# A change to a kernel

A Trainium2 kernel in Tile for eight cores. Each change is traced through the code before it is run; then its result is given, and at the end why.

## The inputs

From the reference program:

~~~python
kernel_name = 'mk_decoder_preln_d1_seqx_r4_81d2ee'
~~~

The reference program's inputs, by name, type and shape, before any split over the cores:

~~~text
x: bfloat16 [4, 512, 512]
ctx_2048: bfloat16 [4, 512, 512]
L0_attn_q_w: bfloat16 [512, 512]
L0_attn_q_b: bfloat16 [512]
L0_attn_k_w: bfloat16 [512, 512]
L0_attn_k_b: bfloat16 [512]
L0_attn_v_w: bfloat16 [512, 512]
L0_attn_v_b: bfloat16 [512]
L0_attn_o_w: bfloat16 [512, 512]
L0_attn_o_b: bfloat16 [512]
L0_ffn_W_up: bfloat16 [512, 512]
L0_ffn_W_down: bfloat16 [512, 512]
L0_ffn_W_gate: bfloat16 [8, 512]
L0_ffn_W_expert: bfloat16 [512, 512]
~~~

## The kernel

This version passes the check below.

~~~python
import numpy as np
import concourse.bass as bass
from concourse import mybir
from concourse.masks import make_identity
from concourse.kernels.custom_comms.operand import get_peer_info
from concourse.libnrt import ArmIdentity
from concourse.replica_groups import get_hbm_peer
BF = mybir.dt.bfloat16
F32 = mybir.dt.float32
AF = mybir.ActivationFunctionType
ALU = mybir.AluOpType
PAIR = ("core_a", "core_b")
SC = 32 ** -0.5
OWN0, OWN1, KA, KB = 0, 1, 2, 3
def input_shard_spec():
    return {"x": (PAIR, None, None), "ctx_2048": (PAIR, None, None)}
def kernel(tc, ins, outs):
    nc = tc.nc
    x, cx, out = ins["x"], ins["ctx_2048"], outs[0]
    W = {k: ins["L0_attn_%s_w" % k] for k in "qkvo"}
    Bi = {k: ins["L0_attn_%s_b" % k] for k in "qkvo"}
    gtab = np.zeros((2, 128, 2), np.float32)
    gtab[0, :, 1] = 1.0
    gtab[1, :, 0] = 1.0
    gate_dram = nc.inline_tensor(gtab, name="gate_table")
    with (
        tc.sbuf_pool(name="sb", bufs=1) as sb,
        tc.sbuf_pool(name="wk", bufs=2) as wk,
        tc.psum_pool(name="ps", bufs=2) as ps,
    ):
        xin = sb.tile([128, 2, 512], BF, name="xin")
        cin = sb.tile([128, 4, 512], BF, name="cin")
        wn = {}
        for k in ("k", "q", "v", "o", "up", "dn", "ex"):
            wn[k] = sb.tile([128, 4, 512], BF, name="wn_" + k)
        wg = sb.tile([8, 512], BF, name="wg")
        qb = sb.tile([128, 4], BF, name="qb")
        kb = sb.tile([128, 4], BF, name="kb")
        vb = sb.tile([128, 512], BF, name="vb")
        ob = sb.tile([1, 512], BF, name="ob")
        gates = sb.tile([128, 2], F32, name="gates")
        zero = sb.tile([128, 512], BF, name="zero")
        nc.vector.memset(zero[:], 0.0)
        ones = sb.tile([1, 128], BF, name="ones")
        nc.vector.memset(ones[:], 1.0)
        def wload(eng, k, src, n=1):
            v = src[:, :].rearrange("(g p) f -> p g f", p=128)
            s = 4 // n
            for i in range(n):
                eng.dma_start(out=wn[k][:, i * s:(i + 1) * s, :], in_=v[:, i * s:(i + 1) * s, :])
        pid0 = nc.sync.partition_id()
        hs = pid0 % 2
        offs = [hs * 128, 384 - hs * 128, 128 - hs * 128, 256 - hs * 256]
        wk_v = W["k"][:, :].rearrange("(g p) f -> p g f", p=128)
        nc.scalar.dma_start(out=wn["k"][:, 0:2, :], in_=wk_v[:, 0:2, :])
        for p in range(2):
            nc.sync.dma_start(out=xin[:, p, :], in_=x[0, bass.ds(offs[p], 128), :])
        nc.scalar.dma_start(out=wn["k"][:, 2:4, :], in_=wk_v[:, 2:4, :])
        wload(nc.sync, "q", W["q"], 2)
        warm = sb.tile([1, 1], F32, name="warm")
        nc.scalar.activation(warm[:], zero[0:1, 0:1], AF.Exp)
        wload(nc.sync, "v", W["v"])
        nc.sync.dma_start(out=kb[:], in_=Bi["k"][:].rearrange("(g p) -> p g", p=128))
        nc.sync.dma_start(out=qb[:], in_=Bi["q"][:].rearrange("(g p) -> p g", p=128))
        nc.sync.dma_start(out=vb[:], in_=Bi["v"][:].partition_broadcast(128))
        nc.sync.dma_start(out=gates[:], in_=gate_dram[bass.ds(hs, 1), :, :].rearrange("a p c -> (a p) c"))
        wload(nc.sync, "o", W["o"])
        nc.sync.dma_start(out=ob[:], in_=Bi["o"][:].rearrange("(a f) -> a f", a=1))
        for p in range(4):
            nc.sync.dma_start(out=cin[:, p, :], in_=cx[0, bass.ds(offs[p], 128), :])
        def late_loads():
            for k in ("up", "dn", "ex"):
                nc.gpsimd.memset(wn[k][0:1, 0, 0:1], 0.0)
            wload(nc.sync, "up", ins["L0_ffn_W_up"])
            wload(nc.sync, "dn", ins["L0_ffn_W_down"])
            wload(nc.sync, "ex", ins["L0_ffn_W_expert"])
            nc.sync.dma_start(out=wg[:], in_=ins["L0_ffn_W_gate"][:, :])
        ident = sb.tile([128, 128], BF, name="ident")
        make_identity(nc, ident[:])
        mb = sb.tile([128, 2, 128], BF, name="mb")
        nc.gpsimd.memset(mb[:], 0.0)
        nc.gpsimd.affine_select(mb[:], mb[:], [[0, 2], [1, 128]], ALU.is_ge, -1e30, base=0, channel_multiplier=-1)
        mhalf = sb.tile([128, 1], F32, name="mhalf")
        nc.gpsimd.memset(mhalf[:], -0.5)
        vaug = sb.tile([128, 2, 16, 33], BF, name="vaug")
        vaugR = sb.tile([128, 2, 16, 33], BF, name="vaugR")
        caug = sb.tile([128, 4, 16, 33], BF, name="caug")
        nc.gpsimd.memset(vaug[:, :, :, 32:33], 1.0)
        nc.gpsimd.memset(caug[:, :, :, 32:33], 1.0)
        vbg = sb.tile([128, 2, 16, 33], BF, name="vbg")
        cag = sb.tile([128, 16, 33], BF, name="cag")
        cbg = sb.tile([128, 16, 33], BF, name="cbg")
        hv = nc.vector.partition_id() % 2
        qsel_off = 128 - hv * 128
        early = sb.tile([1, 1], BF, name="early")
        nc.vector.tensor_copy(early[:], zero[0:1, bass.ds(qsel_off, 1)])
        def stats(parts, st=None):
            mv = wk.tile([128, 2], F32, name="mv", bufs=4)
            if st is None:
                st = wk.tile([128, len(parts), 6], F32, name="st%d" % len(parts), bufs=4)
                for i, s in enumerate(parts):
                    nc.vector.bn_stats(out=st[:, i, :], in_=s)
            nc.vector.bn_aggr(out=mv[:], in_=st[:].rearrange("p a b -> p (a b)"))
            ve = wk.tile([128, 1], F32, name="ve", bufs=4)
            nc.vector.tensor_scalar(ve[:], mv[:, 1:2], 1e-5, None, ALU.add)
            rs = wk.tile([128, 1], F32, name="rs", bufs=4)
            nc.gpsimd.tensor_tensor(rs[:], ve[:], mhalf[:], ALU.pow)
            return mv, rs
        def dummy(dst, n=1):
            for i in range(n):
                nc.tensor.matmul(dst, zero[:, 0:128], zero[:])
        def transpose4(dst, srcs, eng, tag="m", nd=0):
            t = ps.tile([128, 4, 128], BF, name=tag)
            for i, s in enumerate(srcs):
                nc.tensor.transpose(t[:, i, :], s, ident[:])
            if eng == "act":
                nc.scalar.copy(dst, t[:])
            else:
                nc.vector.tensor_copy(dst, t[:])
        def chunks(ap):
            return [ap[:, c * 128:(c + 1) * 128] for c in range(4)]
        wT = {k: sb.tile([128, 4, 512], BF, name="wT_" + k) for k in ("k", "q", "v", "o", "up", "dn")}
        def wtrans(k, g, eng):
            transpose4(wT[k][:, :, g * 128:(g + 1) * 128], chunks(wn[k][:, g, :]), eng)
        def wtrans2(k, a, eng, tag):
            t = ps.tile([128, 2, 4, 128], BF, name=tag)
            for g in range(2):
                for c in range(4):
                    nc.tensor.transpose(t[:, g, c, :], wn[k][:, 2 * a + g, c * 128:(c + 1) * 128], ident[:])
            dst = wT[k][:].rearrange("p c (g o) -> p g c o", g=4)[:, 2 * a:2 * a + 2]
            if eng == "act":
                nc.scalar.copy(dst, t[:])
            else:
                nc.vector.tensor_copy(dst, t[:])
        def trans16(dst, src, engs):
            t = ps.tile([128, 4, 4, 128], BF, name="s")
            for g in range(4):
                for c in range(4):
                    nc.tensor.transpose(t[:, g, c, :], src[:, g, c * 128:(c + 1) * 128], ident[:])
            for a in range(2):
                d = dst.rearrange("p c (g o) -> p g c o", g=4)[:, 2 * a:2 * a + 2]
                if engs[a] == "act":
                    nc.scalar.copy(d, t[:, 2 * a:2 * a + 2])
                else:
                    nc.vector.tensor_copy(d, t[:, 2 * a:2 * a + 2])
        xT = sb.tile([128, 4, 256], BF, name="xT")
        KT = sb.tile([128, 4, 256], BF, name="KT")
        KTR = sb.tile([128, 4, 256], BF, name="KTR")
        KTB = sb.tile([128, 4, 128], BF, name="KTB")
        QT = sb.tile([128, 4, 256], BF, name="QT")
        QS = sb.tile([128, 4, 128], BF, name="QS")
        cT = sb.tile([128, 4, 512], BF, name="cT")
        x2T = sb.tile([128, 4, 256], BF, name="x2T")
        def four(blocks, gp, rp, diag, nd, sel=False, pre=None):
            s = ps.tile([128, 2, 512], F32, name="s")
            dummy(s[:, 0, :], nd)
            if pre:
                pre()
            sv = s[:].rearrange("p i (g t q) -> p i g t q", g=2, t=2)
            for i in range(2):
                if not sel:
                    nc.tensor.matmul(sv[:, i, :, diag, :], ident[:], mb[:], start=True, stop=True)
            for gi in range(2):
                g = 2 * gp + gi
                for t, (K, q) in enumerate(blocks):
                    for i in range(2):
                        rr = slice(32 * (2 * rp + i), 32 * (2 * rp + i) + 32)
                        nc.tensor.matmul(sv[:, i, gi, t, :], K(rr, g), q(rr, g), start=sel, stop=True, skip_group_check=not sel)
            pt = wk.tile([128, 4, 2, 128], BF, name="p1", bufs=8)
            nc.scalar.activation(pt[:], s[:].rearrange("p i (g t q) -> p (i g) t q", g=2, t=2), AF.Exp, scale=SC)
            return pt
        def blk(tile, p):
            return lambda rr, g: tile[rr, g, p * 128:p * 128 + 128]
        def s1(gp, rp, nd=0):
            return four(((blk(KT, 0), blk(QT, 0)), (blk(KTB, 0), blk(QS, 0))), gp, rp, 0, nd)
        def s2(gp, rp, nd=0):
            return four(((blk(KT, 0), blk(QT, 1)), (blk(KT, 1), blk(QT, 1))), gp, rp, 1, nd, True)
        def s3(gp, rp, nd=0, pre=None):
            return four(((blk(cT, 0), blk(x2T, 0)), (blk(cT, KA), blk(x2T, 0))), gp, rp, 0, nd, pre=pre)
        def s5(rp, nd=0):
            s = ps.tile([128, 2, 512], F32, name="s")
            dummy(s[:, 0, :], nd)
            for g in range(4):
                for i in range(2):
                    rr = slice(32 * (2 * rp + i), 32 * (2 * rp + i) + 32)
                    nc.tensor.matmul(s[:, i, g * 128:g * 128 + 128], KTR[rr, g, 0:128], QT[rr, g, 128:256])
            pt = wk.tile([128, 8, 128], BF, name="p5")
            nc.scalar.activation(pt[:], s[:].rearrange("p i (g q) -> p (i g) q", g=4), AF.Exp, scale=SC)
            return pt
        def s4(g, rp, nd=0, pre=None):
            s = ps.tile([128, 2, 512], F32, name="s")
            dummy(s[:, 0, :], nd)
            if pre:
                pre()
            for i in range(2):
                nc.tensor.matmul(s[:, i, 128:256], ident[:], mb[:, 0, :], start=True, stop=True)
            for p in range(4):
                for i in range(2):
                    rr = slice(32 * (2 * rp + i), 32 * (2 * rp + i) + 32)
                    nc.tensor.matmul(s[:, i, p * 128:p * 128 + 128], cT[rr, g, p * 128:p * 128 + 128], x2T[rr, g, 128:256], start=False, stop=True, skip_group_check=True)
            pt = wk.tile([128, 2, 4, 128], BF, name="p4", bufs=8)
            nc.scalar.activation(pt[:].rearrange("p i t q -> p i (t q)"), s[:], AF.Exp, scale=SC)
            return pt
        def pv_mm(h0, nh, terms):
            acc = ps.tile([128, 512], F32, name="pv")
            av = acc[:, 0:nh * 33].rearrange("p (h d) -> p h d", d=33)
            for hi in range(nh):
                lst = terms(h0 + hi)
                for n, (l, rh) in enumerate(lst):
                    nc.tensor.matmul(av[:, hi, :], l, rh, start=n == 0, stop=n == len(lst) - 1)
            rl = wk.tile([128, nh, 1], F32, name="rl%d" % nh, bufs=4)
            nc.vector.reciprocal(rl[:], av[:, :, 32:33])
            return av, rl
        def norm(dst, av, rl):
            nc.vector.tensor_tensor(dst.rearrange("p (h d) -> p h d", d=32), av[:, :, 0:32],
                                    rl[:].to_broadcast([128, rl.shape[1], 32]), ALU.mult)
        def t1of(p1, h):
            g, r = h // 4, h % 4
            return p1[g // 2, r // 2], (r % 2) * 2 + g % 2
        def terms_self(q, p1, p2, p5):
            def f(h):
                g, r = h // 4, h % 4
                t1, idx = t1of(p1, h)
                if q == 0:
                    lst = [(t1[:, idx, 0, :], vaug[:, OWN0, h, :])]
                else:
                    t2, _ = t1of(p2, h)
                    lst = [(t2[:, idx, p, :], vaug[:, p, h, :]) for p in (OWN0, OWN1)]
                    lst.append((p5[r // 2][:, (r % 2) * 4 + g, :], vaugR[:, 0, h, :]))
                lst.append((t1[:, idx, 1, :], vbg[:, q, h, :]))
                return lst
            return f
        def terms_x(q, p3, p4):
            def f(h):
                g, r = h // 4, h % 4
                if q == 0:
                    t, idx = t1of(p3, h)
                    return [(t[:, idx, 0, :], caug[:, OWN0, h, :]), (t[:, idx, 1, :], cag[:, h, :])]
                t = p4[g, r // 2]
                return ([(t[:, r % 2, p, :], caug[:, p, h, :]) for p in (OWN0, OWN1, KA)]
                        + [(t[:, r % 2, KB, :], cbg[:, h, :])])
            return f
        x2 = [sb.tile([128, 512], F32, name="x2_%d" % q) for q in range(2)]
        om = [None, None]
        ctT = [None, None]
        cts = [None, None]
        def self_pv(q, hf, tf):
            if hf == 0:
                cts[q] = wk.tile([128, 512], BF, name="ct")
            av, rl = pv_mm(hf * 8, 8, tf)
            norm(cts[q][:, hf * 256:(hf + 1) * 256], av, rl)
        def self_T(q, nd=0):
            om[q] = ps.tile([128, 512], F32, name="m")
            dummy(om[q][:], nd)
            nc.tensor.matmul(om[q][:], ident[:], xin[:, q, :], start=True, stop=False)
            nc.tensor.matmul(om[q][:], ones[:], ob[:], start=False, stop=False)
            ctT[q] = wk.tile([128, 4, 128], BF, name="ctT")
            transpose4(ctT[q][:], chunks(cts[q][:]), "dve", "pv")
        def self_o(q):
            m = om[q]
            for c in range(4):
                nc.tensor.matmul(m[:], ctT[q][:, c, :], wT["o"][:, c, :], start=False, stop=c == 3)
            om[q] = (m, *stats([m[:]]))
        def self_norm(q):
            m, mv, rs = om[q]
            xn = wk.tile([128, 512], BF, name="xn2")
            nc.vector.tensor_scalar(xn[:], m[:], mv[:, 0:1], rs[:], ALU.subtract, ALU.mult)
            nc.scalar.copy(x2[q][:], m[:])
            return xn
        def self_tail_b(q, xn):
            transpose4(x2T[:, :, q * 128:(q + 1) * 128], chunks(xn[:]), "dve", "pv")
        mine0 = sb.tile([128, 512], BF, name="mine0")
        mine1 = [sb.tile([128, 256], BF, name="mine1%d" % n) for n in range(2)]
        mine = [[mine0[:, 0:256], mine0[:, 256:512]], [m[:] for m in mine1]]
        every0 = sb.tile([128, 8, 512], BF, name="every0")
        every1 = [sb.tile([128, 8, 256], BF, name="every1%d" % n) for n in range(2)]
        x3s = [sb.tile([128, 512], F32, name="x3_%d" % q) for q in range(2)]
        wgT = sb.tile([128, 4, 8], BF, name="wgT")
        x3st = [sb.tile([128, 4, 6], F32, name="x3st_%d" % q) for q in range(2)]
        def x_pv(q, h0, nh, tf):
            sl = slice(h0 * 32, (h0 + nh) * 32)
            ca = wk.tile([128, nh * 32], F32, name="ca%d" % nh, bufs=4)
            av, rl = pv_mm(h0, nh, tf)
            norm(ca[:], av, rl)
            nc.vector.tensor_tensor(x3s[q][:, sl], ca[:], x2[q][:, sl], ALU.add)
            for i in range(h0 // 4, (h0 + nh) // 4):
                nc.vector.bn_stats(out=x3st[q][:, i, :], in_=x3s[q][:, i * 128:(i + 1) * 128])
        def x_center(q):
            mv, rs = stats(None, x3st[q])
            xc = wk.tile([128, 512], BF, name="xc")
            nc.vector.tensor_scalar(xc[:], x3s[q][:], mv[:, 0:1], None, ALU.subtract)
            return xc, rs
        F = [{}, {}]
        def ffn_T(q, xc, rs, nd=0):
            f = F[q]
            f["rs"] = rs
            f["up"] = ps.tile([128, 4, 128], F32, name="m")
            dummy(f["up"][:].rearrange("p a b -> p (a b)"), nd)
            f["nT"] = wk.tile([128, 4, 128], BF, name="nT")
            transpose4(f["nT"][:], chunks(xc[:]), "dve")
        def ffn_lg(q):
            f, rs = F[q], F[q]["rs"]
            lg = ps.tile([128, 8], F32, name="pv")
            for c in range(4):
                nc.tensor.matmul(lg[:], f["nT"][:, c, :], wgT[:, c, :], start=c == 0, stop=c == 3)
            top = wk.tile([128, 8], F32, name="top")
            nc.vector.max(out=top[:], in_=lg[:])
            nm = wk.tile([128, 1], F32, name="nm")
            nc.vector.tensor_scalar(nm[:], top[:, 0:1], rs[:], -1.0, ALU.mult, ALU.mult)
            rw = wk.tile([128, 2], F32, name="rw")
            z = wk.tile([128, 1], F32, name="z")
            nc.scalar.activation(rw[:], top[:, 0:2], AF.Exp, bias=nm[:], scale=rs[:], accum_out=z[:])
            f["rw"], f["z"] = rw, z
        def ffn_lg2(q):
            f, rs, rw, z = F[q], F[q]["rs"], F[q]["rw"], F[q]["z"]
            rz = wk.tile([128, 1], F32, name="rz")
            nc.vector.reciprocal(rz[:], z[:])
            nc.vector.tensor_scalar(rz[:], rz[:], rs[:], None, ALU.mult)
            rn = wk.tile([128, 2], F32, name="rn")
            f["sw"] = wk.tile([128, 1], F32, name="sw")
            nc.vector.tensor_scalar(rn[:], rw[:], rz[:], 0.0, ALU.mult, ALU.add, accum_out=f["sw"][:])
        def ffn_up(q, o0, o1):
            f = F[q]
            for o in range(o0, o1):
                for c in range(4):
                    nc.tensor.matmul(f["up"][:, o, :], wT["up"][:, c, o * 128:(o + 1) * 128], f["nT"][:, c, :], start=c == 0, stop=c == 3)
            if o1 == 4:
                f["hT"] = wk.tile([128, 4, 128], BF, name="hT")
                if q == 0:
                    nc.vector.tensor_scalar(f["hT"][:], f["up"][:], 0.0, None, ALU.max)
                else:
                    nc.scalar.activation(f["hT"][:], f["up"][:], AF.Relu)
        def ffn_ex(q):
            f = F[q]
            ex = ps.tile([128, 512], F32, name="pv")
            for c in range(4):
                nc.tensor.matmul(ex[:], f["nT"][:, c, :], wn["ex"][:, c, :], start=c == 0, stop=c == 3)
            f["t1"] = wk.tile([128, 512], F32, name="t1")
            nc.vector.scalar_tensor_tensor(f["t1"][:], ex[:], f["sw"][:], x3s[q][:], ALU.mult, ALU.add)
        def ffn_dn(q):
            f = F[q]
            for n in range(2):
                sl = slice(n * 256, (n + 1) * 256)
                dn = ps.tile([128, 256], F32, name="m")
                for c in range(4):
                    nc.tensor.matmul(dn[:], f["hT"][:, c, :], wT["dn"][:, c, sl], start=c == 0, stop=c == 3)
                nc.vector.scalar_tensor_tensor(mine[q][n], dn[:], f["rs"][:], f["t1"][:, sl], ALU.mult, ALU.add)
        def kmm(g):
            mk = ps.tile([128, 256], F32, name="pv")
            for c in range(4):
                nc.tensor.matmul(mk[:], wT["k"][:, c, g * 128:(g + 1) * 128], xT[:, c, :], start=c == 0, stop=c == 3)
            nc.scalar.activation(KT[:, g, :], mk[:], AF.Identity, bias=kb[:, g:g + 1])
        def qmm(g):
            mq = ps.tile([128, 256], F32, name="m")
            for c in range(4):
                nc.tensor.matmul(mq[:], wT["q"][:, c, g * 128:(g + 1) * 128], xT[:, c, :], start=c == 0, stop=c == 3)
            nc.vector.tensor_scalar(QT[:, g, :], mq[:], qb[:, g:g + 1], None, ALU.add)
            nc.vector.tensor_copy(QS[:, g, :], QT[:, g, bass.ds(qsel_off, 128)])
        def vmm(p):
            m = ps.tile([128, 512], F32, name=("pv", "m")[p % 2])
            for c in range(4):
                nc.tensor.matmul(m[:], xT[:, c, p * 128:(p + 1) * 128], wT["v"][:, c, :], start=c == 0, stop=c == 3)
            nc.vector.tensor_tensor(
                vaug[:, p, :, 0:32], m[:].rearrange("p (h d) -> p h d", d=32),
                vb[:].rearrange("p (h d) -> p h d", d=32), ALU.add)
        def ctx_cast(p):
            nc.gpsimd.tensor_copy(caug[:, p, :, 0:32], cin[:, p, :].rearrange("p (h d) -> p h d", d=32))
        def ctx(p, eng):
            transpose4(cT[:, :, p * 128:(p + 1) * 128], chunks(cin[:, p, :]), eng)
        ov = out[:, :, :].rearrange("b (t p) f -> p b t f", p=128)
        bufs = [(mine0, every0), (mine1[0], every1[0]), (mine1[1], every1[1])]
        with tc.collective(replica_groups=[list(range(8))], shared_outs=[b[:] for _, b in bufs] + [KTR[:], vaugR[:]], sems=5) as cc:
            place = {}
            for k in range(128):
                place[ArmIdentity(k, n=128).logical] = ArmIdentity(k, n=128).pa
            def swap(dst, src, n):
                for arm in tc.SwitchCoreId([mybir.EngineType.Pool], n=128):
                    to = get_hbm_peer(arm.pa)
                    cc.remote_dma(dst, src, remote_sem=cc.sems[n], pid=to.peer_pid,
                                  routing_id=to.peer_routing_id, dma_engine_mask=to.peer_dma_mask)
                return 16
            def send(*ns):
                for arm in tc.SwitchCoreId([mybir.EngineType.Pool], n=128):
                    rank = arm.logical % 8
                    to = get_peer_info(arm.pa, place[arm.logical - rank])
                    for n in ns:
                        m, e = bufs[n]
                        cc.remote_dma(e[:, rank, :], m[:], remote_sem=cc.sems[n], pid=to.peer_pid,
                                      routing_id=to.peer_routing_id, dma_engine_mask=to.peer_dma_mask)
            def recv_store(n):
                e = bufs[n][1]
                for arm in tc.SwitchCoreId([mybir.EngineType.Pool], n=128):
                    base = arm.logical - arm.logical % 8
                    if arm.logical == base:
                        inc = sum(bin(get_peer_info(place[base + r], arm.pa).peer_dma_mask).count("1") for r in range(8))
                        cc.wait_inc(cc.sems[n], inc, acquire=[e[:]])
                with tc.If(pid0 == 0):
                    ev = e[:].rearrange("p (b h) f -> p b h f", h=2)
                    for h in range(2):
                        t = 3 - h if n else h
                        dst = ov[:, :, t, (n - 1) * 256:n * 256] if n else ov[:, :, t, :]
                        nc.sync.dma_start(out=dst, in_=ev[:, :, h, :])
            with tc.manual_schedule(engines={mybir.EngineType.PE, mybir.EngineType.Pool, mybir.EngineType.DVE, mybir.EngineType.Activation}):
                wz = ps.tile([128, 512], F32, name="pv")
                for i in range(5):
                    nc.tensor.matmul(wz[:], zero[:, 0:128], zero[:])
                def select(pt):
                    nc.gpsimd.affine_select(pt[:, :, 1, :], pt[:, :, 1, :], [[0, 4], [1, 128]], ALU.is_ge, 0.0, base=0, channel_multiplier=-1)
                p1, p2, p3, p4 = {}, {}, {}, {}
                wtrans2("k", 0, "act", "m")
                wtrans2("k", 1, "act", "pv")
                wtrans2("q", 0, "act", "m")
                wtrans2("q", 1, "act", "pv")
                sts, mvs, ves, rss, xns = [], [], [], [], []
                for p in range(2):
                    st = wk.tile([128, 6], F32, name="st")
                    nc.vector.bn_stats(out=st[:], in_=xin[:, p, :])
                    sts.append(st)
                for p in range(2):
                    mv = wk.tile([128, 2], F32, name="mvx")
                    nc.vector.bn_aggr(out=mv[:], in_=sts[p][:])
                    mvs.append(mv)
                for p in range(2):
                    ve = wk.tile([128, 1], F32, name="vex")
                    nc.vector.tensor_scalar(ve[:], mvs[p][:, 1:2], 1e-5, None, ALU.add)
                    rs = wk.tile([128, 1], F32, name="rsx")
                    nc.gpsimd.tensor_tensor(rs[:], ve[:], mhalf[:], ALU.pow)
                    rss.append(rs)
                for p in range(2):
                    xn = wk.tile([128, 512], BF, name="xn")
                    nc.vector.tensor_scalar(xn[:], xin[:, p, :], mvs[p][:, 0:1], rss[p][:], ALU.subtract, ALU.mult)
                    xns.append(xn)
                for p in range(2):
                    transpose4(xT[:, :, p * 128:(p + 1) * 128], chunks(xns[p][:]), "dve", "s")
                for g in range(4):
                    kmm(g)
                swap(KTR[:].rearrange("p g t -> p (g t)"), KT[:].rearrange("p g t -> p (g t)"), 3)
                cc.wait_inc(cc.sems[3], 16, acquire=[KTR[:]])
                for g in range(4):
                    qmm(g)
                p2[0, 0] = s2(0, 0)
                p2[0, 1] = s2(0, 1)
                ctx_cast(0)
                wtrans2("v", 0, "dve", "pv")
                wtrans2("v", 1, "dve", "m")
                select(p2[0, 0])
                p2[1, 0] = s2(1, 0)
                vmm(0)
                ctx_cast(1)
                select(p2[0, 1])
                p2[1, 1] = s2(1, 1)
                vmm(1)
                nc.vector.tensor_copy(KTB[:], KTR[:, :, bass.ds(qsel_off, 128)])
                swap(vaugR[:].rearrange("p t h d -> p (t h d)"), vaug[:].rearrange("p t h d -> p (t h d)"), 4)
                late_loads()
                select(p2[1, 0])
                ctx_cast(2)
                p1[0, 0] = s1(0, 0)
                select(p2[1, 1])
                ctx_cast(3)
                cc.wait_inc(cc.sems[4], 16, acquire=[vaugR[:]])
                wtrans("o", 0, "dve")
                p1[0, 1] = s1(0, 1)
                wtrans("o", 1, "dve")
                for j in range(2):
                    nc.vector.tensor_scalar(vbg[:, j], vaugR[:, bass.ds(1 - hv, 1)].rearrange("p a h d -> p (a h) d"), gates[:, j:j + 1], None, ALU.mult)
                p1[1, 0] = s1(1, 0)
                wtrans("o", 2, "dve")
                p1[1, 1] = s1(1, 1)
                wtrans("o", 3, "dve")
                nc.gpsimd.tensor_scalar(cag[:], caug[:, KA], gates[:, 0:1], None, ALU.mult)
                nc.gpsimd.tensor_scalar(cbg[:], caug[:, KB], gates[:, 1:2], None, ALU.mult)
                tf = terms_self(0, p1, p2, None)
                self_pv(0, 0, tf)
                p5 = [s5(0)]
                self_pv(0, 1, tf)
                p5.append(s5(1))
                trans16(cT[:], cin[:], ("act", "act"))
                self_T(0)
                self_o(0)
                tf = terms_self(1, p1, p2, p5)
                self_pv(1, 0, tf)
                self_pv(1, 1, tf)
                trans16(wT["up"][:], wn["up"][:], ("act", "act"))
                xn0 = self_norm(0)
                self_T(1)
                trans16(wT["dn"][:], wn["dn"][:], ("act", "act"))
                gm = ps.tile([128, 4, 8], BF, name="pv")
                for c in range(4):
                    nc.tensor.transpose(gm[:, c, :], wg[:, c * 128:(c + 1) * 128], ident[0:8, 0:8])
                nc.vector.tensor_copy(wgT[:], gm[:])
                self_tail_b(0, xn0)
                self_o(1)
                p3[0, 0] = s3(0, 0)
                p3[0, 1] = s3(0, 1)
                p3[1, 0] = s3(1, 0, 2)
                p3[1, 1] = s3(1, 1, 2)
                xn1 = self_norm(1)
                p4[0, 0] = s4(0, 0, 2, lambda: self_tail_b(1, xn1))
                tf = terms_x(0, p3, p4)
                p4[0, 1] = s4(0, 1, 1)
                x_pv(0, 0, 8, tf)
                p4[1, 0] = s4(1, 0, 1)
                x_pv(0, 8, 8, tf)
                xc, rs0 = x_center(0)
                p4[1, 1] = s4(1, 1, 2)
                p4[2, 0] = s4(2, 0, 1)
                ffn_T(0, xc, rs0)
                ffn_lg(0)
                ffn_up(0, 0, 2)
                p4[2, 1] = s4(2, 1)
                ffn_up(0, 2, 4)
                ffn_lg2(0)
                tf = terms_x(1, p3, p4)
                p4[3, 0] = s4(3, 0)
                ffn_ex(0)
                p4[3, 1] = s4(3, 1)
                x_pv(1, 0, 8, tf)
                ffn_dn(0)
                send(0)
                x_pv(1, 8, 4, tf)
                x_pv(1, 12, 4, tf)
                xc, rs1 = x_center(1)
                recv_store(0)
                ffn_T(1, xc, rs1, 8)
                ffn_lg(1)
                ffn_up(1, 0, 4)
                ffn_lg2(1)
                ffn_ex(1)
                ffn_dn(1)
                send(1, 2)
                recv_store(1)
                recv_store(2)
~~~

## The check

Each version is built for the chip and then run in the instruction-level simulator with its race detector on. The run must end, and the outputs must be finite and agree with the reference within bounds. A version can fail by a data race, a semaphore race, a deadlock, NaN or inf, wrong values, a read of memory that it has not written, or a refusal by the build. The simulator fills memory that was never written with NaN and refuses most reads of bytes that still belong to an earlier tile. Tile gives a tile its slot at its first write; tiles of one tag take their slots in the order in which the code first writes them, while other ready work may be reordered; a deadlock over slots is found when the kernel is built. The race detector takes semaphore waits and drains, with what follows from them, as order. Queue order serves between TensorE's matmuls and transposes, except in the row-tile case below; on another engine it does not order a compute instruction's write after an earlier compute instruction's read, whatever the distance. It also counts as data races, when nothing orders them, two engines on one PSUM bank and 32-partition quadrant, reads included; two matmuls from different row tiles of one tiling mode into one bank and quadrant; and two Pool instructions in which different Q7 cores both read or both write the same 16 partitions, the cores being counted from each operand's start partition. A wait on an engine's compute instruction covers its earlier compute instructions. Most reads of SBUF or PSUM bytes last written under another tensor's name are refused, padding included.

## Change 1, to the kernel above

~~~diff
--- before.py
+++ after.py
@@ -55,7 +55,7 @@
         nc.scalar.dma_start(out=wn["k"][:, 0:2, :], in_=wk_v[:, 0:2, :])
         for p in range(2):
             nc.sync.dma_start(out=xin[:, p, :], in_=x[0, bass.ds(offs[p], 128), :])
-        nc.scalar.dma_start(out=wn["k"][:, 2:4, :], in_=wk_v[:, 2:4, :])
+        nc.sync.dma_start(out=wn["k"][:, 2:4, :], in_=wk_v[:, 2:4, :])
         wload(nc.sync, "q", W["q"], 2)
         warm = sb.tile([1, 1], F32, name="warm")
         nc.scalar.activation(warm[:], zero[0:1, 0:1], AF.Exp)
@@ -64,23 +64,26 @@
         nc.sync.dma_start(out=qb[:], in_=Bi["q"][:].rearrange("(g p) -> p g", p=128))
         nc.sync.dma_start(out=vb[:], in_=Bi["v"][:].partition_broadcast(128))
         nc.sync.dma_start(out=gates[:], in_=gate_dram[bass.ds(hs, 1), :, :].rearrange("a p c -> (a p) c"))
-        wload(nc.sync, "o", W["o"])
         nc.sync.dma_start(out=ob[:], in_=Bi["o"][:].rearrange("(a f) -> a f", a=1))
-        for p in range(4):
-            nc.sync.dma_start(out=cin[:, p, :], in_=cx[0, bass.ds(offs[p], 128), :])
+        nc.sync.dma_start(out=wg[:], in_=ins["L0_ffn_W_gate"][:, :])
+        def mid_loads():
+            nc.gpsimd.memset(wn["o"][0:1, 0, 0:1], 0.0)
+            nc.gpsimd.memset(cin[0:1, :, 0:1], 0.0)
+            wload(nc.sync, "o", W["o"])
+            for p in range(4):
+                nc.sync.dma_start(out=cin[:, p, :], in_=cx[0, bass.ds(offs[p], 128), :])
         def late_loads():
             for k in ("up", "dn", "ex"):
                 nc.gpsimd.memset(wn[k][0:1, 0, 0:1], 0.0)
             wload(nc.sync, "up", ins["L0_ffn_W_up"])
             wload(nc.sync, "dn", ins["L0_ffn_W_down"])
             wload(nc.sync, "ex", ins["L0_ffn_W_expert"])
-            nc.sync.dma_start(out=wg[:], in_=ins["L0_ffn_W_gate"][:, :])
         ident = sb.tile([128, 128], BF, name="ident")
         make_identity(nc, ident[:])
         mb = sb.tile([128, 2, 128], BF, name="mb")
         nc.gpsimd.memset(mb[:], 0.0)
         nc.gpsimd.affine_select(mb[:], mb[:], [[0, 2], [1, 128]], ALU.is_ge, -1e30, base=0, channel_multiplier=-1)
-        mhalf = sb.tile([128, 1], F32, name="mhalf")
+        mhalf = sb.tile([128, 2], F32, name="mhalf")
         nc.gpsimd.memset(mhalf[:], -0.5)
         vaug = sb.tile([128, 2, 16, 33], BF, name="vaug")
         vaugR = sb.tile([128, 2, 16, 33], BF, name="vaugR")
@@ -104,7 +107,7 @@
             ve = wk.tile([128, 1], F32, name="ve", bufs=4)
             nc.vector.tensor_scalar(ve[:], mv[:, 1:2], 1e-5, None, ALU.add)
             rs = wk.tile([128, 1], F32, name="rs", bufs=4)
-            nc.gpsimd.tensor_tensor(rs[:], ve[:], mhalf[:], ALU.pow)
+            nc.gpsimd.tensor_tensor(rs[:], ve[:], mhalf[:, 0:1], ALU.pow)
             return mv, rs
         def dummy(dst, n=1):
             for i in range(n):
@@ -171,8 +174,8 @@
             return pt
         def blk(tile, p):
             return lambda rr, g: tile[rr, g, p * 128:p * 128 + 128]
-        def s1(gp, rp, nd=0):
-            return four(((blk(KT, 0), blk(QT, 0)), (blk(KTB, 0), blk(QS, 0))), gp, rp, 0, nd)
+        def s1(gp, rp, sel):
+            return four(((blk(KT, 0), blk(QT, 0)), (blk(KTB, 0), blk(QS, 0))), gp, rp, 0, 0, sel)
         def s2(gp, rp, nd=0):
             return four(((blk(KT, 0), blk(QT, 1)), (blk(KT, 1), blk(QT, 1))), gp, rp, 1, nd, True)
         def s3(gp, rp, nd=0, pre=None):
@@ -252,10 +255,10 @@
         def self_T(q, nd=0):
             om[q] = ps.tile([128, 512], F32, name="m")
             dummy(om[q][:], nd)
+            ctT[q] = wk.tile([128, 4, 128], BF, name="ctT")
+            transpose4(ctT[q][:], chunks(cts[q][:]), "dve", "pv")
             nc.tensor.matmul(om[q][:], ident[:], xin[:, q, :], start=True, stop=False)
             nc.tensor.matmul(om[q][:], ones[:], ob[:], start=False, stop=False)
-            ctT[q] = wk.tile([128, 4, 128], BF, name="ctT")
-            transpose4(ctT[q][:], chunks(cts[q][:]), "dve", "pv")
         def self_o(q):
             m = om[q]
             for c in range(4):
@@ -286,9 +289,14 @@
             for i in range(h0 // 4, (h0 + nh) // 4):
                 nc.vector.bn_stats(out=x3st[q][:, i, :], in_=x3s[q][:, i * 128:(i + 1) * 128])
         def x_center(q):
-            mv, rs = stats(None, x3st[q])
+            mv = wk.tile([128, 2], F32, name="mv", bufs=4)
+            nc.vector.bn_aggr(out=mv[:], in_=x3st[q][:].rearrange("p a b -> p (a b)"))
             xc = wk.tile([128, 512], BF, name="xc")
             nc.vector.tensor_scalar(xc[:], x3s[q][:], mv[:, 0:1], None, ALU.subtract)
+            ve = wk.tile([128, 1], F32, name="ve", bufs=4)
+            nc.vector.tensor_scalar(ve[:], mv[:, 1:2], 1e-5, None, ALU.add)
+            rs = wk.tile([128, 1], F32, name="rs", bufs=4)
+            nc.gpsimd.tensor_tensor(rs[:], ve[:], mhalf[:, 0:1], ALU.pow)
             return xc, rs
         F = [{}, {}]
         def ffn_T(q, xc, rs, nd=0):
@@ -297,7 +305,7 @@
             f["up"] = ps.tile([128, 4, 128], F32, name="m")
             dummy(f["up"][:].rearrange("p a b -> p (a b)"), nd)
             f["nT"] = wk.tile([128, 4, 128], BF, name="nT")
-            transpose4(f["nT"][:], chunks(xc[:]), "dve")
+            transpose4(f["nT"][:], chunks(xc[:]), "dve", "pv")
         def ffn_lg(q):
             f, rs = F[q], F[q]["rs"]
             lg = ps.tile([128, 8], F32, name="pv")
@@ -337,14 +345,16 @@
                 nc.tensor.matmul(ex[:], f["nT"][:, c, :], wn["ex"][:, c, :], start=c == 0, stop=c == 3)
             f["t1"] = wk.tile([128, 512], F32, name="t1")
             nc.vector.scalar_tensor_tensor(f["t1"][:], ex[:], f["sw"][:], x3s[q][:], ALU.mult, ALU.add)
-        def ffn_dn(q):
+        def ffn_dn(q, n):
             f = F[q]
-            for n in range(2):
-                sl = slice(n * 256, (n + 1) * 256)
-                dn = ps.tile([128, 256], F32, name="m")
-                for c in range(4):
-                    nc.tensor.matmul(dn[:], f["hT"][:, c, :], wT["dn"][:, c, sl], start=c == 0, stop=c == 3)
-                nc.vector.scalar_tensor_tensor(mine[q][n], dn[:], f["rs"][:], f["t1"][:, sl], ALU.mult, ALU.add)
+            sl = slice(n * 256, (n + 1) * 256)
+            f["dn", n] = dn = ps.tile([128, 256], F32, name="m")
+            for c in range(4):
+                nc.tensor.matmul(dn[:], f["hT"][:, c, :], wT["dn"][:, c, sl], start=c == 0, stop=c == 3)
+        def ffn_out(q, n):
+            f = F[q]
+            sl = slice(n * 256, (n + 1) * 256)
+            nc.vector.scalar_tensor_tensor(mine[q][n], f["dn", n][:], f["rs"][:], f["t1"][:, sl], ALU.mult, ALU.add)
         def kmm(g):
             mk = ps.tile([128, 256], F32, name="pv")
             for c in range(4):
@@ -354,8 +364,10 @@
             mq = ps.tile([128, 256], F32, name="m")
             for c in range(4):
                 nc.tensor.matmul(mq[:], wT["q"][:, c, g * 128:(g + 1) * 128], xT[:, c, :], start=c == 0, stop=c == 3)
-            nc.vector.tensor_scalar(QT[:, g, :], mq[:], qb[:, g:g + 1], None, ALU.add)
-            nc.vector.tensor_copy(QS[:, g, :], QT[:, g, bass.ds(qsel_off, 128)])
+            if g == 1:
+                nc.scalar.activation(QT[:, g, :], mq[:], AF.Identity, bias=qb[:, g:g + 1])
+            else:
+                nc.vector.tensor_scalar(QT[:, g, :], mq[:], qb[:, g:g + 1], None, ALU.add)
         def vmm(p):
             m = ps.tile([128, 512], F32, name=("pv", "m")[p % 2])
             for c in range(4):
@@ -404,130 +416,137 @@
                 wz = ps.tile([128, 512], F32, name="pv")
                 for i in range(5):
                     nc.tensor.matmul(wz[:], zero[:, 0:128], zero[:])
-                def select(pt):
-                    nc.gpsimd.affine_select(pt[:, :, 1, :], pt[:, :, 1, :], [[0, 4], [1, 128]], ALU.is_ge, 0.0, base=0, channel_multiplier=-1)
+                def select(pt, t):
+                    nc.gpsimd.affine_select(pt[:, :, t, :], pt[:, :, t, :], [[0, 4], [1, 128]], ALU.is_ge, 0.0, base=0, channel_multiplier=-1)
                 p1, p2, p3, p4 = {}, {}, {}, {}
                 wtrans2("k", 0, "act", "m")
                 wtrans2("k", 1, "act", "pv")
                 wtrans2("q", 0, "act", "m")
                 wtrans2("q", 1, "act", "pv")
-                sts, mvs, ves, rss, xns = [], [], [], [], []
+                st = wk.tile([128, 2, 6], F32, name="stx")
+                mv = wk.tile([128, 2, 2], F32, name="mvx")
                 for p in range(2):
-                    st = wk.tile([128, 6], F32, name="st")
-                    nc.vector.bn_stats(out=st[:], in_=xin[:, p, :])
-                    sts.append(st)
+                    nc.vector.bn_stats(out=st[:, p, :], in_=xin[:, p, :])
                 for p in range(2):
-                    mv = wk.tile([128, 2], F32, name="mvx")
-                    nc.vector.bn_aggr(out=mv[:], in_=sts[p][:])
-                    mvs.append(mv)
-                for p in range(2):
-                    ve = wk.tile([128, 1], F32, name="vex")
-                    nc.vector.tensor_scalar(ve[:], mvs[p][:, 1:2], 1e-5, None, ALU.add)
-                    rs = wk.tile([128, 1], F32, name="rsx")
-                    nc.gpsimd.tensor_tensor(rs[:], ve[:], mhalf[:], ALU.pow)
-                    rss.append(rs)
+                    nc.vector.bn_aggr(out=mv[:, p, :], in_=st[:, p, :])
+                ve = wk.tile([128, 2], F32, name="vex")
+                nc.vector.tensor_scalar(ve[:], mv[:, :, 1], 1e-5, None, ALU.add)
+                rs = wk.tile([128, 2], F32, name="rsx")
+                nc.gpsimd.tensor_tensor(rs[:], ve[:], mhalf[:], ALU.pow)
+                xns = []
                 for p in range(2):
                     xn = wk.tile([128, 512], BF, name="xn")
-                    nc.vector.tensor_scalar(xn[:], xin[:, p, :], mvs[p][:, 0:1], rss[p][:], ALU.subtract, ALU.mult)
+                    nc.vector.tensor_scalar(xn[:], xin[:, p, :], mv[:, p, 0:1], rs[:, p:p + 1], ALU.subtract, ALU.mult)
                     xns.append(xn)
                 for p in range(2):
                     transpose4(xT[:, :, p * 128:(p + 1) * 128], chunks(xns[p][:]), "dve", "s")
                 for g in range(4):
                     kmm(g)
                 swap(KTR[:].rearrange("p g t -> p (g t)"), KT[:].rearrange("p g t -> p (g t)"), 3)
+                mid_loads()
                 cc.wait_inc(cc.sems[3], 16, acquire=[KTR[:]])
-                for g in range(4):
-                    qmm(g)
+                qmm(0)
+                qmm(1)
                 p2[0, 0] = s2(0, 0)
                 p2[0, 1] = s2(0, 1)
+                qmm(2)
+                qmm(3)
+                nc.vector.tensor_copy(QS[:], QT[:, :, bass.ds(qsel_off, 128)])
+                select(p2[0, 0], 1)
+                select(p2[0, 1], 1)
+                wtrans2("v", 0, "dve", "pv")
+                p2[1, 0] = s2(1, 0)
+                wtrans2("v", 1, "dve", "m")
+                nc.vector.tensor_copy(KTB[:], KTR[:, :, bass.ds(qsel_off, 128)])
+                select(p2[1, 0], 1)
+                p2[1, 1] = s2(1, 1)
+                vmm(0)
+                p1[0, 0] = s1(0, 0, True)
+                vmm(1)
+                select(p2[1, 1], 1)
                 ctx_cast(0)
-                wtrans2("v", 0, "dve", "pv")
-                wtrans2("v", 1, "dve", "m")
-                select(p2[0, 0])
-                p2[1, 0] = s2(1, 0)
-                vmm(0)
-                ctx_cast(1)
-                select(p2[0, 1])
-                p2[1, 1] = s2(1, 1)
-                vmm(1)
-                nc.vector.tensor_copy(KTB[:], KTR[:, :, bass.ds(qsel_off, 128)])
                 swap(vaugR[:].rearrange("p t h d -> p (t h d)"), vaug[:].rearrange("p t h d -> p (t h d)"), 4)
                 late_loads()
-                select(p2[1, 0])
-                ctx_cast(2)
-                p1[0, 0] = s1(0, 0)
-                select(p2[1, 1])
-                ctx_cast(3)
+                p1[0, 1] = s1(0, 1, True)
+                select(p1[0, 0], 0)
                 cc.wait_inc(cc.sems[4], 16, acquire=[vaugR[:]])
+                select(p1[0, 1], 0)
                 wtrans("o", 0, "dve")
-                p1[0, 1] = s1(0, 1)
+                p1[1, 0] = s1(1, 0, True)
                 wtrans("o", 1, "dve")
                 for j in range(2):
                     nc.vector.tensor_scalar(vbg[:, j], vaugR[:, bass.ds(1 - hv, 1)].rearrange("p a h d -> p (a h) d"), gates[:, j:j + 1], None, ALU.mult)
-                p1[1, 0] = s1(1, 0)
-                wtrans("o", 2, "dve")
-                p1[1, 1] = s1(1, 1)
-                wtrans("o", 3, "dve")
-                nc.gpsimd.tensor_scalar(cag[:], caug[:, KA], gates[:, 0:1], None, ALU.mult)
-                nc.gpsimd.tensor_scalar(cbg[:], caug[:, KB], gates[:, 1:2], None, ALU.mult)
+                p1[1, 1] = s1(1, 1, False)
+                select(p1[1, 0], 0)
                 tf = terms_self(0, p1, p2, None)
                 self_pv(0, 0, tf)
+                wtrans("o", 2, "dve")
                 p5 = [s5(0)]
+                wtrans("o", 3, "dve")
                 self_pv(0, 1, tf)
                 p5.append(s5(1))
-                trans16(cT[:], cin[:], ("act", "act"))
+                for p in range(1, 4):
+                    ctx_cast(p)
+                nc.gpsimd.tensor_scalar(cag[:], caug[:, KA], gates[:, 0:1], None, ALU.mult)
                 self_T(0)
                 self_o(0)
+                nc.gpsimd.tensor_scalar(cbg[:], caug[:, KB], gates[:, 1:2], None, ALU.mult)
+                trans16(cT[:], cin[:], ("act", "act"))
                 tf = terms_self(1, p1, p2, p5)
                 self_pv(1, 0, tf)
+                xn0 = self_norm(0)
                 self_pv(1, 1, tf)
+                self_tail_b(0, xn0)
                 trans16(wT["up"][:], wn["up"][:], ("act", "act"))
-                xn0 = self_norm(0)
                 self_T(1)
-                trans16(wT["dn"][:], wn["dn"][:], ("act", "act"))
+                p3[0, 0] = s3(0, 0)
+                self_o(1)
+                p3[0, 1] = s3(0, 1)
+                p3[1, 0] = s3(1, 0, 2)
+                xn1 = self_norm(1)
+                self_tail_b(1, xn1)
+                p3[1, 1] = s3(1, 1)
+                p4[0, 0] = s4(0, 0)
+                trans16(wT["dn"][:], wn["dn"][:], ("dve", "act"))
                 gm = ps.tile([128, 4, 8], BF, name="pv")
                 for c in range(4):
                     nc.tensor.transpose(gm[:, c, :], wg[:, c * 128:(c + 1) * 128], ident[0:8, 0:8])
                 nc.vector.tensor_copy(wgT[:], gm[:])
-                self_tail_b(0, xn0)
-                self_o(1)
-                p3[0, 0] = s3(0, 0)
-                p3[0, 1] = s3(0, 1)
-                p3[1, 0] = s3(1, 0, 2)
-                p3[1, 1] = s3(1, 1, 2)
-                xn1 = self_norm(1)
-                p4[0, 0] = s4(0, 0, 2, lambda: self_tail_b(1, xn1))
                 tf = terms_x(0, p3, p4)
-                p4[0, 1] = s4(0, 1, 1)
+                p4[0, 1] = s4(0, 1)
                 x_pv(0, 0, 8, tf)
-                p4[1, 0] = s4(1, 0, 1)
+                p4[1, 0] = s4(1, 0)
                 x_pv(0, 8, 8, tf)
                 xc, rs0 = x_center(0)
                 p4[1, 1] = s4(1, 1, 2)
-                p4[2, 0] = s4(2, 0, 1)
+                p4[2, 0] = s4(2, 0, 2)
+                p4[2, 1] = s4(2, 1, 2)
                 ffn_T(0, xc, rs0)
                 ffn_lg(0)
-                ffn_up(0, 0, 2)
-                p4[2, 1] = s4(2, 1)
-                ffn_up(0, 2, 4)
+                ffn_up(0, 0, 4)
+                p4[3, 0] = s4(3, 0)
                 ffn_lg2(0)
                 tf = terms_x(1, p3, p4)
-                p4[3, 0] = s4(3, 0)
+                x_pv(1, 0, 8, tf)
+                p4[3, 1] = s4(3, 1)
+                x_pv(1, 8, 4, tf)
                 ffn_ex(0)
-                p4[3, 1] = s4(3, 1)
-                x_pv(1, 0, 8, tf)
-                ffn_dn(0)
-                send(0)
-                x_pv(1, 8, 4, tf)
                 x_pv(1, 12, 4, tf)
                 xc, rs1 = x_center(1)
-                recv_store(0)
-                ffn_T(1, xc, rs1, 8)
+                ffn_dn(0, 0)
+                ffn_dn(0, 1)
+                ffn_out(0, 0)
+                ffn_T(1, xc, rs1, 3)
+                ffn_out(0, 1)
                 ffn_lg(1)
+                send(0)
                 ffn_up(1, 0, 4)
                 ffn_lg2(1)
                 ffn_ex(1)
-                ffn_dn(1)
+                for n in range(2):
+                    ffn_dn(1, n)
+                    ffn_out(1, n)
+                recv_store(0)
                 send(1, 2)
                 recv_store(1)
                 recv_store(2)
~~~

### Trace

**Step 1. Hunks in diff order.**
- The second half of `wn["k"]` moves from the scalar queue to sync.
- `wg` loads up front. The `o` and `cin` loads move into `mid_loads`, behind Pool memsets of `wn["o"]` and `cin`.
- `mhalf` becomes [128,2], and `stats` reads `mhalf[:, 0:1]`.
- `s1` takes `sel`, so three of its four calls drop the mask matmul.
- `self_T` transposes (tag pv) before the two opening matmuls of `om` (tag m).
- `x_center` is written out, with the same tags `mv`, `ve`, `rs`. `ffn_T` transposes through pv.
- `ffn_dn` splits into `ffn_dn(q, n)` and `ffn_out(q, n)`.
- `qmm(1)` evacuates on ScalarE. `QS` is one copy after all four groups.
- The schedule: x statistics merged (`stx`, `mvx`, `vex`, `rsx`); `select` takes `t`; most of the engine order moves; `recv_store(0)` goes after the second row's FFN.

**Step 2. Early loads.** Does anything read `wn["o"]`, `cin` or `wg` before it is filled? The first readers in trace order are `ctx_cast(0)`, `wtrans("o", 0)` and the `gm` transposes. All follow `mid_loads()` or the top-level `wg` load. `wload(nc.sync, "o", W["o"])` covers the memset byte at [0, 0, 0], and each `cin[:, p, :]` DMA covers the memset byte [0, p, 0], so a write-after-write dependency holds each DMA behind its memset. Whole tiles are filled: 4 blocks of 128 rows. The offsets `offs[p]` still come from sync's partition id, and sync issues them.

Could SP block on the late loads while Pool needs `cin`? On Pool the order is the mid memsets, then `ctx_cast(0)`, then the late memsets. A late DMA is ready only after its memset, which follows `ctx_cast(0)`, which follows the `cin` DMA. Any dependency-respecting SP order has `cin` block 0 first, so no cycle forms.

**Step 3. Merged statistics.** `st` is [128,2,6] and `mv` is [128,2,2]. For p=0 and 1 `bn_stats` fills `st[:, p, :]` and `bn_aggr` fills `mv[:, p, :]`. `mv[:, :, 1]` is [128,2] with step 2, matching `ve` [128,2]. The Pool power takes three [128,2] SBUF operands, so no PSUM operand reaches Pool. Scalars `mv[:, p, 0:1]` and `rs[:, p:p + 1]` are both [128,1] fp32. `mhalf` is memset whole. The values are unchanged.

**Step 4. Q order.** `s2(0, ·)` reads g = 0 and 1, written by `qmm(0)` on DVE and `qmm(1)` on ACT. `s2(1, ·)` reads g = 2 and 3, after `qmm(2)` and `qmm(3)`. The two `mq` tiles of g=0 and g=1 are separate m slots, hence separate banks, so DVE and ACT do not meet in a bank. The bias `qb[:, 1:2]` is a [128,1] operand, legal for an ACTIVATE. `QS[:]` [128,4,128] is copied from all four groups of `QT`, one 128-column half of each, before the first `s1`.

**Step 5. Masks.** Is any causal block left unmasked or masked in the wrong place? `s1` has blocks t=0 (KT 0 with QT 0, diagonal) and t=1 (KTB with QS). `select(p1[0, 0], 0)`, `select(p1[0, 1], 0)` and `select(p1[1, 0], 0)` zero t=0 where q < k. `p1[1, 1]` has `sel=False`, so it gets the `mb` matmul at `diag` 0 and no select. The p2 selects use t=1, the diagonal of `s2`; all four are present. Each select precedes its first `self_pv` reader in the trace, so the read-after-write dependency exists.

In PSUM, `start=sel` is now True for each 128-column piece of the three `s1` calls with `sel` True. The Trainium skill's PSUM page says a first matmul clears bits over the bank, not data; nothing accumulates on these pieces, so the values stay. Row tiles 2rp+i write bank i, so different row tiles stay in different banks.

**Step 6. Exchanges.** Pool runs swap 3, two memsets, wait on `sems[3]`, selects, `ctx_cast(0)`, swap 4, late memsets, `select(p1[0, 0], 0)`, wait on `sems[4]`. Swap 3 reads only the local KT. `KTB` follows the first wait. Swap 4 needs vaug from DVE, which follows KTB; that needs only the peer's swap 3. `select(p1[0, 0], 0)` needs KTB and QS, not vaugR. No mutual wait across cores. Both waits keep the increment of 16.

**Step 7. Slots of tag p1 and p4.** The eight p1 slots fill with four p2 tiles and four p1 tiles. `s3(0, 0)` needs the slot of `p2[0, 0]`, last read in `self_pv(1, 0)`, earlier on PE. The other three p2 tiles also finish by `self_pv(1, 1)`. p4 has eight tiles on eight slots.

**Step 8. Slots of tag m.** In the tail the first writes are up(0), dn(0,0), dn(0,1), up(1), dn(1,0), dn(1,1); call the slots X, Y, X, Y, X, Y. dn(0,1) needs up(0) released by the DVE `hT`, already issued. up(1)'s dummies need `ffn_out(0, 0)`, which stands before `ffn_T(1, ...)` on DVE and needs only `t1`, `rs` and dn(0,0). dn(1,0) needs `ffn_out(0, 1)`, also earlier. dn(1,1) needs the Relu of up(1). Each wait points backward. In `self_T`, no other m tile is first written between the allocation of `om` and its first matmul.

**Step 9. Attention tail.** `wtrans("o", 2)` and `("o", 3)` precede `self_o(0)`. `self_tail_b(0, xn0)` precedes `s3`, and `self_tail_b(1, xn1)` precedes `s4(0, 0)`. `cag` and `cbg` follow casts 2 and 3. `x_pv(1, 8, 4)` reads `p4[2, 0]` and `p4[2, 1]`; `x_pv(1, 12, 4)` reads g=3, set by then; the lists are formed at call time.

In `trans16(wT["dn"], ..., ("dve", "act"))`, each g takes 4·128·2 = 1 KiB, so a=0 fills the first 2 KiB bank and a=1 the second. DVE and ACT therefore read different banks, and the PSUM page's collision rule is not met.

**Step 10. Output.** `send(0)` follows both `ffn_out(0, 0)` and `ffn_out(0, 1)`, which fill `mine0`. `mine1` halves are written before `send(1, 2)`. Core 0 waits for `sems[0]` before its own second send, but every core's `send(0)` stands earlier on its Pool queue and only the base arm waits. No circle arises. `rs`, `mv` and `ve` see four uses each on four slots.

**Step 11. Weighing.** No fault was found. The riskiest new access is the mixed DVE/ACT evacuation of the `dn` transposes, closed by the slice `t[:, 2 * a:2 * a + 2]` falling on bank boundaries; next is the Pool masking of p1, closed by the three selects placed before `self_pv(0, ·)`. A pass is forecast, with some doubt left for the Tile ordering of the moved sync loads.

Verdict before the run: it passes the check (chance of passing: 89 in 100).

### Result

The version passed the check.

## Why change 1 passed

A near version deadlocked:

~~~text
concourse.bass_interp.DeadlockException: Deadlock detected!
Tile m_1393 (needed by I-1394, InstMatmult from kernel.py::118) is waiting for a slot of tag 'm' (without tag= or offset=, a tile's tag is its name) of pool 'ps' (bufs=2); all of that tag's slots are held by m_1382, m_1388.
If the tiles on a line above must be live at the same time, raise bufs= for their tag or give some of them another tag.
Core 0, ins I-1395, InstMatmult from kernel.py::118 deadlocked waiting for instruction I-1394, InstMatmult from kernel.py::118 to start in instruction I-1395
[cut]
~~~

From that version to this one:

~~~diff
--- before.py
+++ after.py
@@ -306,5 +306,5 @@
             dummy(f["up"][:].rearrange("p a b -> p (a b)"), nd)
             f["nT"] = wk.tile([128, 4, 128], BF, name="nT")
-            transpose4(f["nT"][:], chunks(xc[:]), "dve")
+            transpose4(f["nT"][:], chunks(xc[:]), "dve", "pv")
         def ffn_lg(q):
             f, rs = F[q], F[q]["rs"]
~~~

The likeliest break is PSUM tag `m`, which has two slots. `ffn_dn` is now split from `ffn_out`, and the tail runs `ffn_dn(0, 0)`, `ffn_dn(0, 1)`, `ffn_out(0, 0)`, `ffn_T(1, xc, rs1, 3)`, `ffn_out(0, 1)`. When `ffn_T(1, ...)` starts, both `m` slots hold `dn` tiles. `ffn_out(0, 0)` frees one, and the three dummies put `up` in it. The other stays with the second `dn` tile until `ffn_out(0, 1)`.

In the near version the transposes took tag `m` as well. They needed the second `dn` tile's slot, while `ffn_out(0, 1)` stood on DVE behind the copy of those same transposes into `nT`. That is a cycle under the manual order. The message says so: `m_1393` waits while `m_1382` and `m_1388` hold the slots, likely the second `dn` tile and the new `up`.

`transpose4(f["nT"][:], chunks(xc[:]), "dve", "pv")` removes it. The `pv` slot taken there is that of `ffn_ex(0)`, whose reader stands earlier on DVE. In the kernel before the change, tag `m` was safe because each `dn` tile was read inside `ffn_dn` before the next `ffn_T`. The rule, that a slot comes at the first write and Tile finds the cycle at build, comes from the stated check and the message. Chip behaviour: not run.

The trace in hindsight. Step 8 decided it: its list of first writes on `m` is right and each wait there points backward. It leaves out why the transposes are absent from that list, and it never checks the `pv` slots they moved to. Step 11 ranked another access as riskiest.

Step 6, "Pool runs swap 3, two memsets, wait on `sems[3]`", is false, and so is its later Pool wait on `sems[4]`: here `cc.wait_inc` without `block_collective=True` executes nothing on Pool, and later accesses of `KTR` and of `vaugR` wait. Step 10, "Core 0 waits for `sems[0]` before its own second send", is false for the same reason: it is the later reads of the acquired buffer that wait, not that send. Its "only the base arm waits" is false too: the arm executes nothing, and the store after the join waits for the largest count over the arms. None of these errors changes the outcome.

The pass settles, for the simulator, the doubt about the moved sync loads.

To carry over. When the reader of a two-slot PSUM tile is moved behind another helper in a manual schedule, list every first write of that tag inside the helper, transposes included, and check that each slot's release stands earlier on its engine.
